# A change to a kernel

A Trainium2 kernel in raw Bass. Each change is traced through the code before it is run; then its result is given, and at the end why.

## The inputs

From the reference program:

~~~python
kernel_name = 'mk_sandwich_d1_jaxref_r4_3a0c24'
~~~

The reference program's inputs, by name, type and shape:

~~~text
L0_attn_x: float32 [16, 1024, 256]
L0_attn_Wq: float32 [256, 256]
L0_attn_Wk: float32 [256, 256]
L0_attn_Wv: float32 [256, 256]
L0_attn_Wo: float32 [256, 256]
L0_attn_lambda_q1: float32 [8]
L0_attn_lambda_k1: float32 [8]
L0_attn_lambda_q2: float32 [8]
L0_attn_lambda_k2: float32 [8]
L0_attn_subln_g: float32 [16]
L0_ffn_gate_w: float32 [32, 256]
L0_ffn_gate_b: float32 [32]
L0_ffn_w1: float32 [32, 257, 1024]
L0_ffn_w2: float32 [32, 1025, 256]
~~~

## The kernel

This version passes the check below. Parts that the changes do not touch are left out, as marked.

~~~python
import math
from contextlib import ExitStack
import numpy as np
import concourse.bass as bass
from concourse import mybir
F32 = mybir.dt.float32
BF16 = mybir.dt.bfloat16
ALU = mybir.AluOpType
ACT = mybir.ActivationFunctionType
AX = mybir.AxisListType
P = 128
S, D = 1024, 256
HEADS, HD = 16, 8
QKH = 2 * HEADS
VD = 2 * HD
EXPERTS, HIDDEN, TOPK = 32, 1024, 8
TILES = S // P
KC = D // P
HALF = S // 2
# ... lines 20 to 22 left out
QUAD = 4
# ... lines 24 to 26 left out
SCALE = HD ** -0.5
EPS = 1e-5
# ... lines 29 to 47 left out
def hinted(nc, eng, first, end, slot=None):
    head = {} if slot is None else {eng.engine: slot}
    return nc.Fori(first, end, engines=(eng.engine,), hint_back_edge=True, head_slot=head)
class Build:
    def __init__(self, nc, io, batches, ctx):
        self.nc, self.io, self.B = nc, io, batches
        def shared(name, shape):
            return ctx.enter_context(nc.sbuf_tensor(name, shape, F32))
# ... lines 56 to 60 left out
        def scratch(name, shape, dtype):
            return nc.dram_tensor(name, shape, dtype).ap()
# ... lines 63 to 68 left out
        self.x1_scr = scratch("x1", (b * S, D), F32)
        self.pick_scr = scratch("picked", (b * EXPERTS, S), F32)
        self.o_scr = scratch("expert_out", (b * EXPERTS, D), F32)
    def project(self):
        nc, io, B = self.nc, self.io, self.B
        CHUNKS = 2 * KC
        RING = CHUNKS
        pairs = B // 2
        with ExitStack() as ctx:
            def sb(name, shape, dt=F32):
                return ctx.enter_context(nc.sbuf_tensor("pr_" + name, shape, dt))
            def sem(name):
                return ctx.enter_context(nc.semaphore("pr_" + name))
# ... lines 82 to 85 left out
            eps, minus_half, zeros = sb("eps", [P, TILES]), sb("minus_half", [P, TILES]), sb("zeros", [P, TILES])
            x_in = sb("x_in", [P, 2, TILES, D])
            stats, mean_var = sb("stats", [P, TILES, 6]), sb("mean_var", [P, TILES, 2])
            var, rstd = sb("var", [P, TILES]), sb("rstd", [P, TILES])
            shift, bias = sb("shift", [P, TILES]), sb("bias", [P, TILES])
# ... lines 91 to 96 left out
            ps_t = ctx.enter_context(nc.psum_tensor("pr_ps_t", [P, 2, HALF], F32))
            ps_q = ctx.enter_context(nc.psum_tensor("pr_ps_q", [P, 2, S], F32))
            ps_v = ctx.enter_context(nc.psum_tensor("pr_ps_v", [P, 2, 2 * D], F32))
            const_loaded, later_loaded, pool_set = sem("const_loaded"), sem("later_loaded"), sem("pool_set")
            ones_set, stacks_loaded = sem("ones_set"), sem("stacks_loaded")
            x_loaded = [sem("x_loaded0"), sem("x_loaded1")]
            var_done, rstd_done, xn_ready = sem("var_done"), sem("rstd_done"), sem("xn_ready")
# ... lines 104 to 110 left out
            dve_step, pool_step, passed = sem("dve_step"), sem("pool_step"), sem("passed")
# ... lines 112 to 128 left out
            def _(sp):
# ... lines 130 to 154 left out
                def batch(n, u, more):
                    if more:
                        load(n + 3, 1 - u)
                    for ch in range(CHUNKS):
                        scr = self.q_scr if ch < KC else self.k_scr
                        sp.wait_ge(part3_done, CHUNKS * n + ch + 1 + 2)
                        dst = scr[bass.ds(n * QKH, QKH)]
# ... lines 162 to 186 left out
            def _(pool):
# ... lines 188 to 194 left out
                def scale(m):
                    pool.wait_ge(var_done, m + 1)
                    nc.gpsimd.tensor_tensor(var[:], mean_var[:, :, 1], eps[:], ALU.add).then_inc(pool_step, 1)
                    pool.wait_ge(pool_step, 3 * m + 1)
                    if not (isinstance(m, int) and m == 0):
                        pool.wait_ge(xn_ready, m)
                    nc.gpsimd.tensor_tensor(rstd[:], var[:], minus_half[:], ALU.pow).then_inc(pool_step, 1)
                    pool.wait_ge(pool_step, 3 * m + 2)
                    nc.gpsimd.tensor_tensor(shift[:], mean_var[:, :, 0], rstd[:], ALU.mult).then_inc(pool_step, 1)
                    pool.wait_ge(pool_step, 3 * m + 3)
                    nc.gpsimd.tensor_tensor(bias[:], zeros[:], shift[:], ALU.subtract).then_inc(rstd_done, 1)
                def add(c, ch):
# ... lines 207 to 232 left out
            def _(act):
# ... lines 234 to 239 left out
                def normalise(m, u):
# ... lines 241 to 243 left out
                    for t in range(TILES):
                        last = nc.scalar.activation(xn[:, t], x_in[:, u, t], ACT.Identity, bias=bias[:, t:t + 1],
                                                    scale=rstd[:, t:t + 1])
# ... lines 247 to 287 left out
            def _(dve):
# ... lines 289 to 291 left out
                def statistics(m, i, u):
                    dve.wait_ge(x_loaded[u], 16 * (i + 1))
                    if not (isinstance(m, int) and m == 0):
                        dve.wait_ge(var_done, m)
                    for t in range(TILES):
                        last = nc.vector.bn_stats(stats[:, t], x_in[:, u, t])
                    last.then_inc(dve_step, 1)
                    dve.wait_ge(dve_step, m + 1)
                    if not (isinstance(m, int) and m == 0):
                        dve.wait_ge(rstd_done, m)
                    dve.sem_inc(passed, 1)
                    for t in range(TILES):
                        last = nc.vector.bn_aggr(mean_var[:, t], stats[:, t])
                    last.then_inc(var_done, 1)
# ... lines 306 to 310 left out
                def slot(n, i, u, ch, has, more, more2):
# ... lines 312 to 315 left out
                    first, second = (from_odd[:, 0], from_odd[:, 1]) if ch % 2 else (rotated[:, ch // 2, 0],
# ... lines 317 to 337 left out
            def _(pe):
                pe.sem_inc(v_done, 8)
                pe.wait_ge(const_loaded, 16 * CONSTS)
                def transposes(m, banks):
                    pe.wait_ge(xn_ready, m + 1)
                    for j in banks:
                        pe.wait_ge(t_copied, 4 * m + j - 1 + 2)
                        for t in range(4):
                            last = nc.tensor.transpose(ps_t[:, j % 2, t * P:(t + 1) * P],
                                                       xn[:, 4 * (j // KC) + t, (j % KC) * P:(j % KC + 1) * P], ident[:])
                        last.then_inc(t_done, 1)
                def slot(n, i, u, ch, has, more, more2):
# ... lines 350 to 354 left out
                    for half in range(2):
                        for k in range(KC):
                            last = nc.tensor.matmul(
# ... lines 358 to 363 left out
                    for j in range(2):
                        t = 2 * ch + j
                        for k in range(KC):
                            last = nc.tensor.matmul(
# ... lines 368 to 372 left out
    def attend(self):
        nc, io, B = self.nc, self.io, self.B
        quads = B * QKH // QUAD
        BUFS = STACK_BUFS
# ... lines 377 to 384 left out
        TRIES = QUAD * TILES
        SIDE = TRIES // 2
        BLK = 32
        BLOCKS = HALF // BLK
        loops = quads // BUFS - 1
        PE_HEAD, ACT_HEAD, DVE_HEAD = 200, 144, 192
        with ExitStack() as ctx:
            def sb(name, shape, dt=F32):
                return ctx.enter_context(nc.sbuf_tensor("at_" + name, shape, dt))
            def sem(name):
                return ctx.enter_context(nc.semaphore("at_" + name))
# ... lines 396 to 399 left out
            zeros, negated, rest = sb("zeros", [P, BLK]), sb("negated", [P, BLK]), sb("rest", [P, BLK])
# ... lines 401 to 403 left out
            second, both = sb("second", [P, BLOCKS, VD]), sb("both", [P, BLOCKS])
# ... lines 405 to 407 left out
            sixteen_eps, minus_half = sb("sixteen_eps", [P, BLOCKS]), sb("minus_half", [P, BLOCKS])
# ... lines 409 to 412 left out
            ps_m = ctx.enter_context(nc.psum_tensor("at_ps_m", [P, 2, S], F32))
            ps_o = ctx.enter_context(nc.psum_tensor("at_ps_o", [P, HALF], F32))
# ... lines 415 to 423 left out
            max_stored, attn_done, out_done = sem("max_stored"), sem("attn_done"), sem("out_done")
# ... lines 425 to 430 left out
            passed = sem("passed")
# ... lines 432 to 578 left out
            def _(act):
                act.wait_ge(lam_dots, 1)
                nc.scalar.activation(lam_exp[:], lam_dot[:], ACT.Exp).then_inc(lam_exps, 1)
                act.sem_inc(exp_done, SLOTS)
                act.sem_inc(sums_read, 1)
                def exponentials(n, u, first, end):
                    for j in range(first, end):
# ... lines 586 to 588 left out
                        nc.scalar.activation(e[:, j % E_BUFS], ps_e[:, bank(u, j)], ACT.Exp,
                                             scale=SCALE).then_inc(exp_done, 1)
                def copy_sums(n, c):
                    act.wait_ge(sums_done, GROUPS * n + TILES * (c + 1) + E_GROUPS)
                    act.wait_ge(crossed_done, 2 * n + 2)
                    nc.scalar.copy(sums[:, c], ps_o[:]).then_inc(sums_read, 1)
# ... lines 595 to 608 left out
            def _(dve):
                nc.vector.memset(largest[:], 0.0).then_inc(largest_set, 1)
                dve.wait_ge(largest_set, 1)
                dve.sem_inc(max_done, 2)
                for u in range(2):
                    dve.sem_inc(out_stored[u], 16 * QUAD)
                def maximum(m, u, j):
                    dve.wait_ge(tries_done, TRIES * m + j + 1)
                    nc.vector.reduce_max(largest[:, u % 2, j // SIDE, j % SIDE:j % SIDE + 1], ps_m[:, j % 2], AX.X).then_inc(max_done, 1)
                def turn_maxima(m, u, c):
                    dve.wait_ge(max_done, TRIES * m + SIDE * (c + 1) + 2)
# ... lines 620 to 625 left out
                def turn_out(n, u):
                    dve.wait_ge(attn_done, n + 1)
                    dve.wait_ge(out_stored[u % 2], 16 * QUAD * ((n + 2 - u % 2) // 2))
                    nc.vector.transpose(out[:, u % 2], attn_t[:].rearrange("p b s v -> p (b s v)")).then_inc(out_done, 1)
# ... lines 630 to 647 left out
                for j in range(2):
                    last = nc.vector.tensor_tensor(lam_prod[:, j], lam_in[:, 2 * j], lam_in[:, 2 * j + 1], ALU.mult)
                last.then_inc(lam_step, 1)
                dve.wait_ge(lam_step, 1)
                nc.vector.reduce_sum(lam_dot[:], lam_prod[:], AX.X).then_inc(lam_dots, 1)
                dve.wait_ge(lam_exps, 1)
                nc.vector.tensor_scalar(neg_lam[:], lam_exp[:, 1:2], lam_exp[:, 0:1], -LAMBDA_INIT, ALU.subtract,
                                        ALU.add).then_inc(lam_done, 1)
# ... lines 656 to 668 left out
            def _(pe):
                pe.sem_inc(sums_done, E_GROUPS)
                for u in range(BUFS):
                    pe.sem_inc(stacks_loaded[u], 16 * STACK_DMAS)
                def score(n, u, j):
                    c, kt, pair, half = j // 32, j // QUAD % TILES, j // 2 % 2, j % 2
# ... lines 675 to 680 left out
                def weighted_sums(i, u, g, columns):
# ... lines 682 to 689 left out
                    first = (0 if c else VD * TILES) + kt
                    for tile in range(QUAD):
                        last = nc.tensor.matmul(
# ... lines 693 to 696 left out
                    if columns.stop == HALF:
                        last.then_inc(sums_done, 1)
                def attempt(m, u, j, half):
# ... lines 700 to 703 left out
                    last = nc.tensor.matmul(ps_m[:, j % 2, half * HALF:(half + 1) * HALF],
# ... lines 705 to 707 left out
                    if half == 1:
                        last.then_inc(tries_done, 1)
# ... lines 710 to 746 left out
    def route(self):
        nc, io, B = self.nc, self.io, self.B
        merged_t = self.merged_t
        TURN = 4
        ROWS = PAIR * EXPERTS
        turns = B // TURN
        BANKS = TILES // 2
        SIDE = TILES // 2
        TRANSPOSES, MERGES = 4, 3
        TURN_USES = TURN * TRANSPOSES + 2 * MERGES
        with ExitStack() as ctx:
            def sb(name, shape, dt=F32):
                return ctx.enter_context(nc.sbuf_tensor("ro_" + name, shape, dt))
            def sem(name):
                return ctx.enter_context(nc.semaphore("ro_" + name))
            ident, wo_in, gain, gate_w, gate_b = self.ident, self.wo_in, self.gain, self.gate_w, self.gate_b
            wo = sb("wo", [P, KC, D])
            eps, minus_half, zeros = sb("eps", [P, TILES]), sb("minus_half", [P, TILES]), sb("zeros", [P, TILES])
# ... lines 765 to 771 left out
            x1 = sb("x1", [P, 2, TILES, D])
# ... lines 773 to 775 left out
            others, picked = sb("others", [ROWS, S]), sb("picked", [ROWS, 2, S])
# ... lines 777 to 781 left out
            ps_t = ctx.enter_context(nc.psum_tensor("ro_ps_t", [P, 2, HALF], F32))
            ps_l = ctx.enter_context(nc.psum_tensor("ro_ps_l", [P, S], F32))
            pool_set, wo_done, first_loaded = sem("pool_set"), sem("wo_done"), sem("first_loaded")
            attn_loaded, x_loaded = [sem("attn_loaded0"), sem("attn_loaded1")], [sem("x_loaded0"), sem("x_loaded1")]
            y_done, y_var_done, y_rstd_done = sem("y_done"), sem("y_var_done"), sem("y_rstd_done")
            z_done, x1_done, x_var_done, x_rstd_done = sem("z_done"), sem("x1_done"), sem("x_var_done"), sem("x_rstd_done")
# ... lines 788 to 793 left out
            passed, pe_passed = sem("passed"), sem("pe_passed")
# ... lines 795 to 815 left out
            def _(sp):
                for u in range(2):
                    sp.dma_start(attn[:, u], self.attn_scr[u * D:(u + 1) * D].rearrange("(k p) s -> p k s", p=P)).then_inc(
                        attn_loaded[u], 16)
                    sp.dma_start(x_in[:, u], x[u]).then_inc(x_loaded[u], 16)
                def one(i, u, y, norm, turn, gate, more=True):
                    n = TURN * i + u
                    if y and more:
                        sp.wait_ge(y_done, BANKS * (n + 1))
                        sp.dma_start(attn[:, u % 2], self.attn_scr[bass.ds((n + 2) * D, D)].rearrange(
                            "(k p) s -> p k s", p=P)).then_inc(attn_loaded[u % 2], 16)
                    if gate and u % 2 == 1:
                        q = 2 * i - 2 + u // 2
                        sp.wait_ge(picked_done, q + 1)
                        sp.dma_start(self.pick_scr[bass.ds(ROWS * q, ROWS)], picked[:, u // 2]).then_inc(
                            picked_stored[u // 2], 16)
                    if y:
                        sp.wait_ge(x1_done, 2 * (n + 1))
                        sp.dma_start(self.x1_scr[bass.ds(n * S, S)].rearrange("(t p) d -> p t d", p=P), x1[:, u % 2]).then_inc(
                            x1_stored[u % 2], 16)
                    if y and more:
                        sp.dma_start(x_in[:, u % 2], x[bass.ds(n + 2, 1)].rearrange("o p t d -> (o p) t d")).then_inc(
                            x_loaded[u % 2], 16)
                def weights_for_experts(j):
                    sp.dma_start(self.w1_first[:, j], io["w1"][j, 0:D, :].rearrange("(k p) h -> p k h", p=P)).then_inc(
                        first_loaded, 16)
                    sp.dma_start(self.w2_first[:, j], io["w2"][j, 0:HIDDEN, :].rearrange("(k p) d -> p k d", p=P)).then_inc(
# ... lines 843 to 853 left out
                for u in range(TURN):
                    one(turns, u, False, u < 1, u < 2, True)
# ... lines 856 to 860 left out
            def _(pool):
                nc.gpsimd.memset(eps[:], EPS).then_inc(pool_set, 1)
                nc.gpsimd.memset(minus_half[:], -0.5).then_inc(pool_set, 1)
                nc.gpsimd.memset(zeros[:], 0.0).then_inc(pool_set, 1)
                nc.gpsimd.memset(merged_t[:], 0.0).then_inc(pool_set, 1)
                pool.wait_ge(pool_set, 4)
                for u in range(2):
                    pool.sem_inc(x1_stored[u], 16)
                def one(i, u, y, norm, turn, gate):
                    n = TURN * i + u
                    steps = 7 * n - 1 if norm else 0
                    def scale(side, links):
                        tiles = slice(side * SIDE, (side + 1) * SIDE)
                        pool.wait_ge(y_var_done, 2 * n + side + 1)
                        nc.gpsimd.tensor_tensor(y_var[:, tiles], y_mv[:, tiles, 1], eps[:, tiles], ALU.add).then_inc(pool_step, 1)
                        pool.wait_ge(pool_step, links + 1)
                        nc.gpsimd.tensor_tensor(y_rstd[:, tiles], y_var[:, tiles], minus_half[:, tiles], ALU.pow).then_inc(
                            pool_step, 1)
                        pool.wait_ge(pool_step, links + 2)
                        nc.gpsimd.tensor_tensor(y_shift[:, tiles], y_mv[:, tiles, 0], y_rstd[:, tiles], ALU.mult).then_inc(
                            pool_step, 1)
                        pool.wait_ge(pool_step, links + 3)
                        nc.gpsimd.tensor_tensor(y_bias[:, tiles], zeros[:, tiles], y_shift[:, tiles], ALU.subtract).then_inc(
                            y_rstd_done, 1)
                    if y:
                        scale(0, steps)
                        steps = steps + 3
                    if norm:
                        pool.wait_ge(x_var_done, n)
                        nc.gpsimd.tensor_tensor(x_var[:], x_mv[:, :, 1], eps[:], ALU.add).then_inc(pool_step, 1)
                        pool.wait_ge(pool_step, steps + 1)
                        nc.gpsimd.tensor_tensor(x_rstd[:], x_var[:], minus_half[:], ALU.pow).then_inc(x_rstd_done, 1)
                        steps = steps + 1
                    if y:
                        scale(1, steps)
                        pool.wait_ge(x_loaded[u % 2], 16 * (2 * i + u // 2 + 1))
                        for side in range(2):
                            tiles = slice(side * SIDE, (side + 1) * SIDE)
                            pool.wait_ge(z_done, 2 * n + side + 1 + 2)
                            nc.gpsimd.tensor_tensor(x1[:, u % 2, tiles], x1[:, u % 2, tiles], x_in[:, u % 2, tiles],
                                                    ALU.add).then_inc(x1_done, 1)
                rounds(pool, one)
            @block.scalar
            def _(act):
                act.wait_ge(pool_set, 4)
                act.sem_inc(t_copied, 2)
                act.sem_inc(z_done, 2)
                def one(i, u, y, norm, turn, gate):
# ... lines 909 to 912 left out
                    def norm_y(side):
                        act.wait_ge(y_rstd_done, 2 * n + side + 1)
                        for t in range(side * SIDE, (side + 1) * SIDE):
                            out = nc.scalar.activation(x1[:, u % 2, t], ps_y[:, t], ACT.Identity, bias=y_bias[:, t:t + 1],
                                                       scale=y_rstd[:, t:t + 1])
                        out.then_inc(z_done, 1)
# ... lines 919 to 921 left out
                    if turn:
                        if not (isinstance(i, int) and i == 0):
# ... lines 924 to 933 left out
                    if merge:
                        act.wait_ge(t_done, use + end + 2)
                        nc.scalar.copy(merged[:], ps_t[0:ROWS, bank(i, u, end + 1), 0:D]).then_inc(t_copied, 1)
                        act.wait_ge(t_done, use + end + 3)
                        nc.scalar.copy(merged_t[:, :, :, bass.ds(PAIR * q, PAIR)],
                                       ps_t[:, bank(i, u, end + 2), 0:KC * ROWS].rearrange(
                                           "p (k b e) -> p k e b", k=KC, b=PAIR)).then_inc(t_copied, 1)
                    if gate and u % 2 == 0:
                        act.wait_ge(max_done, q + 1)
                        nc.scalar.activation(weights[:], logits[:], ACT.Exp, bias=neg_max[:], accum_out=total[:]).then_inc(
# ... lines 944 to 946 left out
            def _(dve):
                nc.vector.tensor_scalar(wo[:].rearrange("p k n -> p (k n)"), wo_in[:].rearrange("p k n -> p (k n)"),
                                        gain[:], math.sqrt(VD) * (1.0 - LAMBDA_INIT), ALU.mult, ALU.mult).then_inc(wo_done, 1)
                for j in range(2):
                    dve.sem_inc(picked_stored[j], 16)
                def one(i, u, y, norm, turn, gate):
# ... lines 953 to 955 left out
                    def y_statistics(side):
                        for bank in range(side * BANKS // 2, (side + 1) * BANKS // 2):
                            dve.wait_ge(y_done, BANKS * n + bank + 1)
                            for t in (2 * bank, 2 * bank + 1):
                                out = nc.vector.bn_stats(y_stats[:, t], ps_y[:, t])
                        out.then_inc(y_step, 1)
                        dve.wait_ge(y_step, 2 * n + side + 1)
                        dve.sem_inc(passed, 1)
                        for t in range(side * SIDE, (side + 1) * SIDE):
                            out = nc.vector.bn_aggr(y_mv[:, t], y_stats[:, t])
# ... lines 966 to 968 left out
                    if gate and u % 2 == 1:
# ... lines 970 to 977 left out
                        nc.vector.scalar_tensor_tensor(out=picked[:, u // 2], in0=others[:], scalar=inv_total[:],
                                                       in1=weights[:], op0=ALU.mult, op1=ALU.mult).then_inc(picked_done, 1)
                    if norm:
                        for side in range(2):
                            dve.wait_ge(x1_done, 2 * (n - 1) + side + 1)
                            for t in range(side * SIDE, (side + 1) * SIDE):
                                out = nc.vector.bn_stats(x_stats[:, t], x1[:, b, t])
                        out.then_inc(x_step, 1)
                        dve.wait_ge(x_step, n)
                        dve.sem_inc(passed, 1)
                        for t in range(TILES):
                            out = nc.vector.bn_aggr(x_mv[:, t], x_stats[:, t])
# ... lines 990 to 992 left out
                    if gate and u % 2 == 0:
                        dve.wait_ge(logits_done, q + 1)
                        nc.vector.tensor_scalar(logits[:], ps_l[0:ROWS], gate_b[:], None, ALU.add).then_inc(logits_read, 1)
                        dve.wait_ge(logits_read, q + 1)
                        dve.sem_inc(passed, 1)
                        nc.vector.max(out=top[:], in_=logits[:]).then_inc(gate_step, 1)
                        dve.wait_ge(gate_step, 4 * q + 1)
                        nc.vector.tensor_scalar(neg_max[:], top[:, 0:1], -1.0, None, ALU.mult).then_inc(max_done, 1)
                    if norm:
# ... lines 1002 to 1004 left out
                        for t in range(TILES):
                            out = nc.vector.tensor_scalar(xn[:, (u - 1) % TURN, t], x1[:, b, t], x_mv[:, t, 0:1],
                                                          x_rstd[:, t:t + 1], ALU.subtract, ALU.mult)
# ... lines 1008 to 1010 left out
            def _(pe):
                pe.wait_ge(wo_done, 1)
                def one(i, u, y, norm, turn, gate):
# ... lines 1014 to 1018 left out
                    def project(banks):
                        for bank in banks:
                            pe.wait_ge(z_done, 2 * n + bank // 2 + 1)
# ... lines 1022 to 1025 left out
                            out.then_inc(y_done, 1)
# ... lines 1027 to 1029 left out
                    if turn:
                        pe.wait_ge(xn_done, n - 1)
                        for j in range(TRANSPOSES):
                            pe.wait_ge(t_copied, use + j + 1)
                            for t in range(SIDE):
                                out = nc.tensor.transpose(ring[j][:, t * P:(t + 1) * P],
                                                          xn[:, (u - 2) % TURN, SIDE * (j // KC) + t, (j % KC) * P:(j % KC + 1) * P],
                                                          ident[:])
                            out.then_inc(t_done, 1)
                    if merge:
                        pe.wait_ge(picked_done, q + 1)
                        pe.wait_ge(t_copied, use + end + 1)
                        pe.sem_inc(pe_passed, 1)
                        for t in range(TILES):
                            out = nc.tensor.transpose(ring[end][:, t * ROWS:(t + 1) * ROWS],
                                                      picked[:, (u - 1) // 2, t * P:(t + 1) * P], ident[0:ROWS, 0:ROWS])
                        out.then_inc(t_done, 1)
                    if turn and u % 2 == 1:
                        pe.wait_ge(t_copied, use + TRANSPOSES + 2)
                        if not (isinstance(i, int) and i == 0):
                            pe.wait_ge(logits_read, 2 * i - 1 + u // 2)
                        for half in range(2):
                            for k in range(KC):
                                for j in range(PAIR):
                                    out = nc.tensor.matmul(
                                        ps_l[j * EXPERTS:(j + 1) * EXPERTS, half * HALF:(half + 1) * HALF], gate_w[:, k],
                                        xn_t[:, j, k, half * HALF:(half + 1) * HALF], start=(k == 0), stop=(k == KC - 1),
                                        tile_position=(0, 32 * j))
                        out.then_inc(logits_done, 1)
                    if merge:
                        pe.wait_ge(t_copied, use + end + 1 + 2)
                        for t in range(TILES):
                            for j in range(PAIR):
                                out = nc.tensor.matmul(ring[end + 1][j * EXPERTS:(j + 1) * EXPERTS, 0:D],
                                                       picked_t[:, t, j * EXPERTS:(j + 1) * EXPERTS],
# ... lines 1065 to 1067 left out
                    if merge:
                        pe.wait_ge(t_copied, use + end + 2 + 2)
                        pe.sem_inc(pe_passed, 1)
                        for k in range(KC):
                            out = nc.tensor.transpose(ring[end + 2][:, k * ROWS:(k + 1) * ROWS], merged[:, k * P:(k + 1) * P],
                                                      ident[0:ROWS, 0:ROWS])
                        out.then_inc(t_done, 1)
                rounds(pe, one)
    def experts(self):
        nc, io, B = self.nc, self.io, self.B
        merged_t = self.merged_t
        quads = EXPERTS // 4
        JC = HIDDEN // P
        with ExitStack() as ctx:
            def sb(name, shape, dt=F32):
                return ctx.enter_context(nc.sbuf_tensor("ex_" + name, shape, dt))
            def sem(name):
                return ctx.enter_context(nc.semaphore("ex_" + name))
            ident, one_hot, b1, b2 = self.ident, self.one_hot, self.b1, self.b2
            w1 = [self.w1_first, sb("w1_second", [P, 4, KC, HIDDEN])]
# ... lines 1088 to 1094 stand in the diff
            x1_loaded = sem("x1_loaded")
            w1_loaded, w2_loaded = [sem("w1_loaded0"), sem("w1_loaded1")], [sem("w2_loaded0"), sem("w2_loaded1")]
# ... lines 1097 to 1102 stand in the diff
                def load(q, u):
                    sp.wait_ge(h_done, q - 1 + 2)
                    for j in range(4):
                        sp.dma_start(w1[u][:, j], io["w1"][bass.ds(4 * q + j, 1), 0:D, :].rearrange(
                            "o (k p) h -> (o p) k h", p=P)).then_inc(w1_loaded[u], 16)
                    sp.wait_ge(o_done, q - 1 + 2)
                    for j in range(4):
                        sp.dma_start(w2[u][:, j], io["w2"][bass.ds(4 * q + j, 1), 0:HIDDEN, :].rearrange(
                            "o (k p) d -> (o p) k d", p=P)).then_inc(w2_loaded[u], 16)
                load(1, 1)
                with hinted(nc, sp, 1, quads // 2) as i:
# ... lines 1114 to 1120 stand in the diff
            def _(pool):
                with hinted(nc, pool, 0, quads // 2) as i:
                    for u in range(2):
                        q = 2 * i + u
                        pool.wait_ge(o_done, q - 1 + 2)
                        nc.gpsimd.tensor_copy(tokens[:, u], merged_t[:, :, bass.ds(4 * q, 4), :]).then_inc(staged, 1)
                        nc.gpsimd.tensor_copy(own[:, u], one_hot[:, bass.ds(4 * q, 4), :]).then_inc(staged, 1)
            @block.scalar
            def _(act):
                for u in range(2):
                    act.sem_inc(stored[u], 64)
                out_rows = self.o_scr.rearrange("(b e) d -> e b d", e=EXPERTS)
                with hinted(nc, act, 0, quads // 2) as i:
                    for u in range(2):
                        q = 2 * i + u
                        act.wait_ge(h_done, q + 1 + 2)
                        act.wait_ge(t_done, q + 1)
                        nc.scalar.activation(hidden[:], ps_h[:], ACT.Gelu).then_inc(gelu_done, 1)
                        act.wait_ge(o_copied, q + 1 + 1)
                        for j in range(4):
                            act.dma_start(out_rows[bass.ds(4 * q + j, 1)].rearrange("o b d -> (o b) d"),
                                          out[32 * j:32 * j + B, u]).then_inc(stored[u], 16)
                for u in range(2):
                    act.wait_ge(stored[u], 64 * (quads // 2) + 64)
            @block.vector
            def _(dve):
                dve.sem_inc(o_copied, 1)
                with hinted(nc, dve, 0, quads // 2) as i:
                    for u in range(2):
                        q = 2 * i + u
                        dve.wait_ge(t_done, q + 1 + 1)
                        dve.wait_ge(o_done, q + 2)
# ... lines 1153 to 1159 stand in the diff
                pe.sem_inc(o_done, 2)
                pe.sem_inc(t_done, 1)
                pe.sem_inc(w1_loaded[0], 64)
                pe.sem_inc(w2_loaded[0], 64)
                with hinted(nc, pe, 0, quads // 2) as i:
                    for u in range(2):
                        q = 2 * i + u
                        pe.wait_ge(staged, 2 * (q + 1))
                        pe.wait_ge(w1_loaded[u], 64 * (i + 1))
                        for half in range(2):
                            cols = slice(half * HALF, (half + 1) * HALF)
                            for k in range(KC + 1):
                                for j in range(4):
                                    out_j = ps_h[32 * j:32 * j + 32, cols]
                                    if k < KC:
                                        last = nc.tensor.matmul(out_j, tokens[:, u, k, j], w1[u][:, j, k, cols],
                                                                start=(k == 0), stop=False, tile_position=(0, 32 * j))
                                    else:
                                        last = nc.tensor.matmul(out_j, own[:, u, j], b1[:, cols], start=False, stop=True,
                                                                tile_position=(0, 32 * j))
                        last.then_inc(h_done, 1)
                        pe.wait_ge(gelu_done, q + 1)
                        for k in range(JC):
                            last = nc.tensor.transpose(ps_t[:, k], hidden[:, k * P:(k + 1) * P], ident[:])
                        last.then_inc(t_done, 1)
                        pe.wait_ge(t_copied, q + 1)
                        pe.wait_ge(w2_loaded[u], 64 * (i + 1))
                        pe.wait_ge(o_copied, q + 1)
                        for k in range(JC + 1):
                            for j in range(4):
                                out_j = ps_o[32 * j:32 * j + 32, 0:D]
                                if k < JC:
                                    last = nc.tensor.matmul(out_j, hidden_t[:, k, 32 * j:32 * j + 32], w2[u][:, j, k],
                                                            start=(k == 0), stop=False, tile_position=(0, 32 * j))
                                else:
                                    last = nc.tensor.matmul(out_j, own[:, u, j], b2[:], start=False, stop=True,
                                                            tile_position=(0, 32 * j))
                        last.then_inc(o_done, 1)
    def scatter(self):
        nc, io, B = self.nc, self.io, self.B
        BUFS = 4
        RING = 4
        SIDE = TILES // 2
        with ExitStack() as ctx:
            def sb(name, shape, dt=F32):
# ... lines 1205 to 1253 stand in the diff
                if turns > 1:
                    with hinted(nc, sp, 0, turns - 1) as i:
                        for u in range(BUFS):
                            store(BUFS * i + u, u)
                            load(BUFS * (i + 1) + u, u)
                            load_x1(BUFS * (i + 1) + u, u)
                for u in range(BUFS):
                    store(B - BUFS + u, u)
                for u in range(BUFS):
# ... lines 1263 to 1298 stand in the diff
                    for k in range(UNITS):
# ... lines 1300 to 1346 stand in the diff
        b = Build(nc, io, batches, ctx)
        with (nc.sbuf_tensor("q_stack", [P, STACK_BUFS, 2, 2, S], BF16) as b.q_stack,
              nc.sbuf_tensor("k_stack", [P, STACK_BUFS, 2, 2, S], BF16) as b.k_stack):
            b.project()
            b.attend()
        with (nc.sbuf_tensor("merged_t", [P, KC, EXPERTS, 32], F32) as b.merged_t,
              nc.sbuf_tensor("w1_first", [P, 4, KC, HIDDEN], F32) as b.w1_first,
              nc.sbuf_tensor("w2_first", [P, 4, HIDDEN // P, D], F32) as b.w2_first):
            b.route()
            with nc.sbuf_tensor("x1_ring", [P, 4, TILES, D], F32) as b.x1_ring:
                b.experts()
                b.scatter()
def constants():
    pos = np.arange(S, dtype=np.float32)[:, None]
    freq = np.float32(1.0) / np.float32(THETA) ** (np.float32(2.0) * np.arange(HD // 2, dtype=np.float32) / np.float32(HD))
    angle = (pos * freq).astype(np.float64)
    cos, sin = np.cos(angle).T, np.sin(angle).T
    return {
# ... lines 1365 to 1367 left out
        "one_hot": np.repeat(np.eye(EXPERTS, dtype=np.float32)[:, :, None], 32, axis=2),
# ... lines 1369 to 1373 left out
def kernel(**inputs):
# ... lines 1375 to 1377 left out
    for short in ("Wq", "Wk"):
        heads = arrays[short].reshape(D, QKH, HALF_HD, 2)
        arrays[short] = np.ascontiguousarray(heads.transpose(0, 3, 1, 2).reshape(D, D))
# ... lines 1381 to 1383 left out
    io = {name: nc.dram_tensor(f"in_{name}", a.shape, mybir.dt.from_np(a.dtype), kind="ExternalInput").ap()
          for name, a in arrays.items()}
    batches = arrays["x"].shape[0]
    io["out"] = nc.dram_tensor("out", (batches, S, D), F32, kind="ExternalOutput").ap()
    build(nc, io, batches)
    result = run_bass_kernel_spmd(nc, [{f"in_{name}": a for name, a in arrays.items()}], core_ids=[0])
    return result.results[0]["out"]
~~~

## The check

Each version is built for the chip and then run in the instruction-level simulator with its race detector on. The run must end, and the outputs must be finite and agree with the reference within bounds. A version can fail by a data race, a semaphore race, a deadlock, NaN or inf, wrong values, a read of memory that it has not written, or a refusal by the build. The simulator fills memory that was never written with NaN and refuses most reads of bytes that still belong to an earlier tile.

## Change 1, to the kernel above

~~~diff
--- before.py
+++ after.py
@@ -1088,7 +1088,7 @@
             w2 = [self.w2_first, sb("w2_second", [P, 4, JC, D])]
             tokens, own = sb("tokens", [P, 2, KC, 4, 32]), sb("own", [EXPERTS, 2, 4, 32])
             hidden, hidden_t = sb("hidden", [P, HIDDEN]), sb("hidden_t", [P, JC, P])
-            out = sb("out", [P, 2, D])
+            out, row_sum = sb("out", [P, 2, D]), sb("row_sum", [P, 1])
             ps_h = ctx.enter_context(nc.psum_tensor("ex_ps_h", [P, HIDDEN], F32))
             ps_t = ctx.enter_context(nc.psum_tensor("ex_ps_t", [P, JC, P], F32))
             ps_o = ctx.enter_context(nc.psum_tensor("ex_ps_o", [P, HALF], F32))
@@ -1097,6 +1097,7 @@
             staged, h_done, gelu_done, t_done, t_copied = (sem("staged"), sem("h_done"), sem("gelu_done"), sem("t_done"),
                                                            sem("t_copied"))
             o_done, o_copied, stored = sem("o_done"), sem("o_copied"), [sem("stored0"), sem("stored1")]
+            sum_done = sem("sum_done")
             block = ctx.enter_context(nc.Block())
             @block.sync
             def _(sp):
@@ -1114,7 +1115,7 @@
                     for u in range(2):
                         load(2 * i + u, u)
                 for n in range(4):
-                    sp.dma_start(self.x1_ring[:, n], self.x1_scr[n * S:(n + 1) * S].rearrange("(t p) d -> p t d", p=P)).then_inc(
+                    sp.dma_start(self.x1_ring[:, n], self.x1_scr[n * S:(n + 1) * S].rearrange("(p t) d -> p t d", p=P)).then_inc(
                         x1_loaded, 16)
                 sp.wait_ge(x1_loaded, 64)
             @block.gpsimd
@@ -1153,7 +1154,10 @@
                         nc.vector.tensor_copy(hidden_t[:], ps_t[:]).then_inc(t_copied, 1)
                         dve.wait_ge(o_done, q + 1 + 2)
                         dve.wait_ge(stored[u], 64 * i + 64)
-                        nc.vector.tensor_copy(out[:, u], ps_o[:, 0:D]).then_inc(o_copied, 1)
+                        nc.vector.reduce_sum(row_sum[:], ps_o[:, 0:D], AX.X).then_inc(sum_done, 1)
+                        dve.wait_ge(sum_done, q + 1)
+                        nc.vector.scalar_tensor_tensor(out=out[:, u], in0=row_sum[:].to_broadcast([P, D]), scalar=-1.0 / D,
+                                                       in1=ps_o[:, 0:D], op0=ALU.mult, op1=ALU.add).then_inc(o_copied, 1)
             @block.tensor
             def _(pe):
                 pe.sem_inc(h_done, 2)
@@ -1205,49 +1209,37 @@
                 return ctx.enter_context(nc.sbuf_tensor("sc_" + name, shape, dt))
             def sem(name):
                 return ctx.enter_context(nc.semaphore("sc_" + name))
-            eps, minus_half, zeros = sb("eps", [P, SIDE]), sb("minus_half", [P, SIDE]), sb("zeros", [P, SIDE])
-            picked, expert_out = sb("picked", [P, BUFS, S]), sb("expert_out", [P, BUFS, D])
+            minus_half, zeros = sb("minus_half", [P, SIDE]), sb("zeros", [P, 1])
+            picked, expert_out = sb("picked", [EXPERTS, BUFS, S]), sb("expert_out", [EXPERTS, BUFS, D])
             x1 = self.x1_ring
-            stats, mean_var = sb("stats", [P, SIDE, 6]), sb("mean_var", [P, RING, SIDE, 2])
-            var, rstd = sb("var", [P, SIDE]), sb("rstd", [P, RING, SIDE])
-            shift, bias = sb("shift", [P, SIDE]), sb("bias", [P, RING, SIDE])
+            stats, mean_var = sb("stats", [P, 2, SIDE, 6]), sb("mean_var", [P, 2, SIDE, 2])
+            var, rstd = sb("var", [P, 2, SIDE]), sb("rstd", [P, RING, SIDE])
             out = sb("out", [P, BUFS, TILES, D])
             ps = ctx.enter_context(nc.psum_tensor("sc_ps", [P, RING, SIDE, D], F32))
-            pool_set, cleared = sem("pool_set"), [sem("cleared0"), sem("cleared1")]
+            pool_set = sem("pool_set")
             loaded = [sem(f"loaded{u}") for u in range(BUFS)]
             x1_loaded = [sem(f"x1_loaded{u}") for u in range(BUFS)]
-            y_done, var_done, rstd_done, z_done = sem("y_done"), sem("var_done"), sem("rstd_done"), sem("z_done")
-            out_done = [sem("out_done0"), sem("out_done1")]
+            y_done, stats_done, mean_done, var_done = sem("y_done"), sem("stats_done"), sem("mean_done"), sem("var_done")
+            rstd_done, z_done, added, applied = sem("rstd_done"), sem("z_done"), sem("added"), sem("applied")
             stored = [sem(f"stored{u}") for u in range(BUFS)]
-            dve_step, pool_step, passed = sem("dve_step"), sem("pool_step"), sem("passed")
-            dst = io["out"].rearrange("b (t p) d -> b p t d", p=P)
+            sp_passed, pool_passed, pe_passed, act_passed, dve_passed = sem("sp_passed"), sem("pool_passed"), sem("pe_passed"), sem("act_passed"), sem("dve_passed")
+            dst = io["out"].rearrange("b (p t) d -> b p t d", p=P)
             turns = B // BUFS
             UNITS = 2 * BUFS
-            LEAD = 2
+            LAST = SIDE - 1
             block = ctx.enter_context(nc.Block())
-            def ahead(eng, first, second):
-                for k in range(LEAD):
-                    first(k, k)
-                if turns > 1:
-                    with hinted(nc, eng, 0, turns - 1) as i:
-                        for k in range(UNITS):
-                            first(UNITS * i + k + LEAD, (k + LEAD) % UNITS)
-                            second(i, k)
-                for k in range(UNITS):
-                    if k + LEAD < UNITS:
-                        first(UNITS * (turns - 1) + k + LEAD, k + LEAD)
-                    second(turns - 1, k)
             @block.sync
             def _(sp):
                 def load(n, u):
-                    sp.dma_start(picked[0:EXPERTS, u], self.pick_scr[bass.ds(n * EXPERTS, EXPERTS)]).then_inc(loaded[u], 16)
-                    sp.dma_start(expert_out[0:EXPERTS, u], self.o_scr[bass.ds(n * EXPERTS, EXPERTS)]).then_inc(loaded[u], 16)
+                    sp.dma_start(picked[:, u], self.pick_scr[bass.ds(n * EXPERTS, EXPERTS)]).then_inc(loaded[u], 16)
+                    sp.dma_start(expert_out[:, u], self.o_scr[bass.ds(n * EXPERTS, EXPERTS)]).then_inc(loaded[u], 16)
                 def load_x1(n, u):
-                    sp.dma_start(x1[:, u], self.x1_scr[bass.ds(n * S, S)].rearrange("(t p) d -> p t d", p=P)).then_inc(
+                    sp.dma_start(x1[:, u], self.x1_scr[bass.ds(n * S, S)].rearrange("(p t) d -> p t d", p=P)).then_inc(
                         x1_loaded[u], 16)
                 def store(n, u):
-                    for half in range(2):
-                        sp.wait_ge(out_done[half], 2 * (n + 1))
+                    sp.wait_ge(added, 2 * (n + 1))
+                    sp.sem_inc(sp_passed, 1)
+                    sp.wait_ge(applied, 2 * (n + 1) + RING)
                     sp.dma_start(dst[bass.ds(n, 1)].rearrange("o p t d -> (o p) t d"), out[:, u]).then_inc(stored[u], 16)
                 for u in range(BUFS):
                     load(u, u)
@@ -1263,36 +1255,36 @@
                     sp.wait_ge(stored[u], 16 * (turns + 1))
             @block.gpsimd
             def _(pool):
-                nc.gpsimd.memset(eps[:], EPS).then_inc(pool_set, 1)
                 nc.gpsimd.memset(minus_half[:], -0.5).then_inc(pool_set, 1)
                 nc.gpsimd.memset(zeros[:], 0.0).then_inc(pool_set, 1)
-                pool.wait_ge(pool_set, 3)
-                nc.gpsimd.memset(expert_out[P // 2:P], 0.0).then_inc(cleared[1], 1)
-                nc.gpsimd.memset(picked[P // 2:P], 0.0).then_inc(cleared[1], 1)
-                pool.wait_ge(cleared[1], 2)
+                pool.wait_ge(pool_set, 2)
+                for u in range(BUFS):
+                    pool.sem_inc(x1_loaded[u], 16)
                 def scale(m, k):
-                    r = k % RING
                     pool.wait_ge(var_done, m + 1)
-                    nc.gpsimd.tensor_tensor(var[:], mean_var[:, r, :, 1], eps[:], ALU.add).then_inc(pool_step, 1)
-                    pool.wait_ge(pool_step, 3 * m + 1)
-                    nc.gpsimd.tensor_tensor(rstd[:, r], var[:], minus_half[:], ALU.pow).then_inc(pool_step, 1)
-                    pool.wait_ge(pool_step, 3 * m + 2)
-                    nc.gpsimd.tensor_tensor(shift[:], mean_var[:, r, :, 0], rstd[:, r], ALU.mult).then_inc(pool_step, 1)
-                    pool.wait_ge(pool_step, 3 * m + 3)
-                    nc.gpsimd.tensor_tensor(bias[:, r], zeros[:], shift[:], ALU.subtract).then_inc(rstd_done, 1)
-                def residual(i, k):
-                    m, u, t = UNITS * i + k, k // 2, k % 2 * SIDE
-                    if k % 2 == 0:
-                        pool.wait_ge(x1_loaded[u], 16 * (i + 1))
+                    nc.gpsimd.tensor_tensor(rstd[:, k % RING], var[:, k % 2], minus_half[:], ALU.pow).then_inc(rstd_done, 1)
+                def residual(m, i, k):
+                    u, t0 = k // 2, k % 2 * SIDE
+                    pool.wait_ge(x1_loaded[u], 16 * (i + 1))
+                    pool.sem_inc(pool_passed, 1)
                     pool.wait_ge(z_done, m + 1 + RING)
-                    nc.gpsimd.tensor_tensor(out[:, u, t], out[:, u, t], x1[:, u, t], ALU.add).then_inc(
-                        out_done[0], 1)
-                ahead(pool, scale, residual)
+                    tiles = slice(t0, t0 + LAST)
+                    nc.gpsimd.tensor_tensor(out[:, u, tiles], out[:, u, tiles], x1[:, u, tiles], ALU.add).then_inc(added, 1)
+                def unit(i, k, first=False):
+                    m = UNITS * i + k
+                    scale(m, k)
+                    if not first:
+                        residual(m - 1, i - (k == 0), (k - 1) % UNITS)
+                for k in range(UNITS):
+                    unit(0, k, k == 0)
+                if turns > 1:
+                    with hinted(nc, pool, 1, turns) as i:
+                        for k in range(UNITS):
+                            unit(i, k)
+                residual(UNITS * turns - 1, turns - 1, UNITS - 1)
             @block.scalar
             def _(act):
-                act.sem_inc(z_done, RING)
-                for u in range(BUFS):
-                    act.sem_inc(x1_loaded[u], 16)
+                act.wait_ge(pool_set, 2)
                 for u in range(BUFS):
                     act.sem_inc(stored[u], 16)
                 with hinted(nc, act, 0, turns) as i:
@@ -1300,47 +1292,75 @@
                         m, u, t0 = UNITS * i + k, k // 2, k % 2 * SIDE
                         act.wait_ge(rstd_done, m + 1)
                         if k % 2 == 0:
+                            act.sem_inc(act_passed, 1)
                             act.wait_ge(stored[u], 16 * i + 16)
-                        for t in range(SIDE):
+                        for t in range(LAST):
                             last = nc.scalar.activation(out[:, u, t0 + t], ps[:, k % RING, t], ACT.Identity,
-                                                        bias=bias[:, k % RING, t:t + 1], scale=rstd[:, k % RING, t:t + 1])
+                                                        bias=zeros[:], scale=rstd[:, k % RING, t:t + 1])
                         last.then_inc(z_done, 1)
             @block.vector
             def _(dve):
-                nc.vector.memset(expert_out[EXPERTS:P // 2], 0.0).then_inc(cleared[0], 1)
-                nc.vector.memset(picked[EXPERTS:P // 2], 0.0).then_inc(cleared[0], 1)
-                def statistics(m, k):
-                    if not (isinstance(m, int) and m == 0):
-                        dve.wait_ge(var_done, m)
+                def statistics(m, k, tiles):
+                    for t in tiles:
+                        dve.wait_ge(y_done, SIDE * m + t + 1)
+                        last = nc.vector.bn_stats(stats[:, k % 2, t], ps[:, k % RING, t])
+                    if tiles[-1] == LAST:
+                        last.then_inc(stats_done, 1)
+                def mean(m, k):
+                    dve.wait_ge(stats_done, m + 1)
+                    dve.sem_inc(dve_passed, 1)
                     for t in range(SIDE):
-                        dve.wait_ge(y_done, SIDE * m + t + 2 - t % 2)
-                        last = nc.vector.bn_stats(stats[:, t], ps[:, k % RING, t])
-                    last.then_inc(dve_step, 1)
-                    dve.wait_ge(dve_step, m + 1)
-                    dve.sem_inc(passed, 1)
-                    for t in range(SIDE):
-                        last = nc.vector.bn_aggr(mean_var[:, k % RING, t], stats[:, t])
-                    last.then_inc(var_done, 1)
-                def residual(i, k):
-                    m, u, t = UNITS * i + k, k // 2, k % 2 * SIDE + 1
-                    if k % 2 == 0:
-                        dve.wait_ge(x1_loaded[u], 16 * (i + 1))
-                    dve.wait_ge(z_done, m + 1 + RING)
-                    nc.vector.tensor_tensor(out[:, u, t:t + 3], out[:, u, t:t + 3], x1[:, u, t:t + 3], ALU.add).then_inc(
-                        out_done[1], 1)
-                ahead(dve, statistics, residual)
+                        last = nc.vector.bn_aggr(mean_var[:, k % 2, t], stats[:, k % 2, t])
+                    last.then_inc(mean_done, 1)
+                def variance(m, k):
+                    dve.wait_ge(mean_done, m + 1)
+                    nc.vector.tensor_scalar(var[:, k % 2], mean_var[:, k % 2, :, 1], EPS, None, ALU.add).then_inc(var_done, 1)
+                def apply(m, i, k):
+                    u, t = k // 2, k % 2 * SIDE + LAST
+                    dve.wait_ge(rstd_done, m + 1)
+                    dve.sem_inc(dve_passed, 1)
+                    dve.wait_ge(x1_loaded[u], 16 * (i + 1))
+                    dve.sem_inc(dve_passed, 1)
+                    dve.wait_ge(stored[u], 16 * i + 16)
+                    nc.vector.scalar_tensor_tensor(out=out[:, u, t], in0=ps[:, k % RING, LAST],
+                                                   scalar=rstd[:, k % RING, LAST:LAST + 1], in1=x1[:, u, t],
+                                                   op0=ALU.mult, op1=ALU.add).then_inc(applied, 1)
+                def unit(i, k, before=2):
+                    m = UNITS * i + k
+                    if before > 0:
+                        mean(m - 1, k - 1)
+                    statistics(m, k, (0, 1))
+                    if before > 0:
+                        variance(m - 1, k - 1)
+                    statistics(m, k, (2, 3))
+                    if before > 1:
+                        apply(m - 2, i - (k < 2), (k - 2) % UNITS)
+                for k in range(UNITS):
+                    unit(0, k, k)
+                if turns > 1:
+                    with hinted(nc, dve, 1, turns) as i:
+                        for k in range(UNITS):
+                            unit(i, k)
+                m = UNITS * turns - 1
+                mean(m, UNITS - 1)
+                apply(m - 1, turns - 1, UNITS - 2)
+                variance(m, UNITS - 1)
+                apply(m, turns - 1, UNITS - 1)
             @block.tensor
             def _(pe):
-                for j in range(2):
-                    pe.wait_ge(cleared[j], 2)
+                pe.sem_inc(z_done, RING)
+                pe.sem_inc(applied, RING)
                 with hinted(nc, pe, 0, turns) as i:
                     for k in range(UNITS):
                         m, u, t0 = UNITS * i + k, k // 2, k % 2 * SIDE
                         if k % 2 == 0:
                             pe.wait_ge(loaded[u], 32 * (i + 1))
                         pe.wait_ge(z_done, m + 1)
+                        pe.sem_inc(pe_passed, 1)
+                        pe.wait_ge(applied, m + 1)
                         for t in range(SIDE):
-                            nc.tensor.matmul(ps[:, k % RING, t], picked[:, u, (t0 + t) * P:(t0 + t + 1) * P],
+                            nc.tensor.matmul(ps[:, k % RING, t],
+                                             picked[:, u].rearrange("e (p t) -> e t p", t=TILES)[:, t0 + t],
                                              expert_out[:, u], start=True, stop=True).then_inc(y_done, 1)
 def build(nc, io, batches):
     with ExitStack() as ctx:
~~~

### Trace

1. Hunks in order.
 - experts: adds `row_sum` [P,1] and the semaphore `sum_done`.
 - The four `x1_ring` loads change from `(t p)` to `(p t)`.
 - DVE replaces the `ps_o` copy by `reduce_sum`, a wait, and `scalar_tensor_tensor` into `out[:, u]`.
 - scatter buffers: `picked` and `expert_out` shrink to 32 partitions; `stats`, `mean_var` and `var` get two slots; `shift` and `bias` go; `zeros` becomes [P,1].
 - scatter semaphores: `cleared`, `out_done`, `dve_step` and `pool_step` go; `stats_done`, `mean_done`, `added`, `applied` and the passed ones arrive.
 - sp: row layout `(p t)`; stores wait on `added` and `applied`.
 - Pool: one pow per unit, and three-tile residual adds.
 - ACT: three tiles per unit, with zero bias.
 - DVE: per-tile `y_done` waits, split mean and variance, and `apply` on tile 3.
 - PE: K=32, strided stationary operand, an added `applied` wait.

2. Is the centring in experts right? Each `ps_o` row is one (expert, batch) pair, and the new line yields ps_o - row_sum/D. A weighted sum of centred rows has zero mean, so `z = y * rstd` needs no shift, and `bias=zeros[:]` suits it. The fused instruction has one PSUM tensor input (`in1`); `in0` is SBUF. That keeps the Trainium skill's PSUM page, which allows VectorE at most one PSUM tensor input.

3. Is `row_sum` ordered? Within q, `dve.wait_ge(sum_done, q + 1)` separates write from read: 1 at q=0, 4 at q=3, 8 at q=7. For the next write, DVE waits `o_done >= q+1+2`. PE reaches that increment for q+1 only after `pe.wait_ge(o_copied, q + 1)` with q raised by one, which needs the fused instruction of q finished. `o_copied` still rises once per q. Closed both ways.

4. Does the row permutation match everywhere? x1_scr holds rows in natural order, since its writer views them as `(t p)` on both sides. The ring now holds row 8p+t at [p,t]. The stationary operand takes `"e (p t) -> e t p"` with t=8, so tile T gives column 8p+T on output partition p. `dst` uses `b (p t) d`. Rows 0, 1 and 1023 land at [0,0], [0,1] and [127,7] on all three. It agrees.

5. Who writes the narrower buffers first? Both loads fill all 32 partitions, and PE waits `32 * (i + 1)`, two DMAs of 16. The clearing memsets served rows 32 to 127, which no longer exist. `minus_half` and `zeros` are set before Pool's wait of 2, and ACT waits 2 as well. EPS is now an immediate in `variance`. Nothing unwritten is read here.

6. Ring reuse. Unit m uses ps slot m%4. PE starts with `z_done` and `applied` at 4, so m=0..3 pass. At m=4 it waits for 5 on each, meaning ACT and DVE finished unit 0; at m=7 it waits 8, meaning unit 3. The `rstd` slot has four entries and the write of m follows `var_done`, which follows PE's m, which follows both readers of m-4. Closed.

7. Two-slot DVE buffers. `statistics(m)` overwrites stats of m-2; `variance(m-2)` in unit m-1 already waited `mean_done >= m-1`. `mean(m)` in unit m+1 overwrites mean_var of m-2, read by `variance(m-2)`; `apply(m-2)` in unit m waited `rstd_done >= m-1`, which follows that read and Pool's read of `var`. For m=2 that is `rstd_done >= 1`. These hold.

8. Deadlock? DVE in unit 4 needs PE unit 4, which needs `applied` 5, hence apply(0), issued at the end of unit 2. ACT needs `rstd_done`, and Pool needs `var_done` of m, issued in DVE unit m+1 before apply(m-1). At the tail DVE runs mean(m), apply(m-1), variance(m), apply(m), with every producer earlier. Stores follow `added` 2(n+1) and `applied` 2(n+1)+4: for n=0, 2 and 6. No cycle. `x1_loaded` gets Pool's 16 first; the DMA that raises it again is issued only after units that used it.

9. PSUM geometry. `ps` is [P,4,4,256] F32: a tile is 1 KiB per partition, so a 2 KiB bank holds two tiles. In slot 0, tiles 0 and 1 are bank 0, tiles 2 and 3 bank 1. Every access covers all 128 partitions, so all four quadrants.

10. Can DVE read a bank while PE still writes it? The removed wait was `SIDE * m + t + 2 - t % 2`: 2, 2, 4, 4 for m=0, so the second tile of a bank was written before either read. The new wait is `SIDE * m + t + 1`: 1, 2, 3, 4. PE issues four matmuls with no wait between them:
`nc.tensor.matmul(ps[:, k % RING, t], ... ).then_inc(y_done, 1)`
The increment of t=0 lets `bn_stats(stats[:, k % 2, t], ps[:, k % RING, t])` read bank 0 while the matmul of t=1 writes the other half of bank 0. Unit 0 already has this, and every odd tile repeats it. The columns are disjoint, but the PSUM page of the Trainium skill states that a TensorE write and a VectorE read of one bank and quadrant collide whatever the address, and that the hardware does not arbitrate. Neither `z_done` nor `applied` helps, since both guard the previous use of the slot. No line orders the pair.

11. The other end of the unit. ACT after `rstd_done >= m+1` reads tiles 0 to 2; DVE's `apply` after the same count reads tile 3. Tiles 2 and 3 share a bank, with no order between the two engines. By the same page, read against read also collides. The previous version left this reading to ACT alone.

12. Weighing. Layout, centring, slot reuse and counts close. The bank pair of step 10 is open from the first unit: an early read becomes ready exactly as the next matmul into that bank starts, unless DVE is still busy elsewhere. Step 11 adds a second unordered pair. A bank conflict is expected to be the first report; the remaining doubt is whether the detector works at bank granularity.

Verdict before the run: it fails with a data race (chance of passing: 24 in 100).

### Result

The version failed with a data race.

~~~text
PsumBankConflict: PSUM bank conflict (core 0): DVE READ(sc_ps) and the earlier PE WRITE(sc_ps) both use PSUM bank 0, partitions 0-31, and nothing orders them: the earlier instruction is PE instruction #33842 and engine DVE is only synchronized with PE instructions through #33841.
Prior Instruction I-13257 :  PE Matmult out=[dt.float32@sc_ps_set+256:[[4096, 128], [1, 256]]] in=[dt.float32@sc_expert_out_set:[[1024, 32], [1, 256]], dt.float32@sc_picked_set+1:[[4096, 32], [8, 128]]] start_tensor_calc=True stop_tensor_calc=True tile_size=(32, 128) tile_position=(0, 0)  update:S[sc_y_done]++1
Current Instruction I-12763 : DVE BNStats wait:S[sc_y_done]>=1 out=[dt.float32@sc_stats_set:[[48, 128], [1, 6]]] in=[dt.float32@sc_ps_set:[[4096, 128], [1, 256]]] 
~~~

## Trying a fix

Step 10 names this fault: the DVE BNStats with `sc_y_done>=1` reads bank 0 while PE instruction #33842 writes offset 256 (tile 1), DVE being synchronized only through #33841. The wait needs the pair's count. Step 11's unordered ACT and DVE reads of tiles 2 and 3 need mending too.

~~~diff
--- before.py
+++ after.py
@@ -1303,5 +1303,5 @@
                 def statistics(m, k, tiles):
                     for t in tiles:
-                        dve.wait_ge(y_done, SIDE * m + t + 1)
+                        dve.wait_ge(y_done, SIDE * m + t + 2 - t % 2)
                         last = nc.vector.bn_stats(stats[:, k % 2, t], ps[:, k % RING, t])
                     if tiles[-1] == LAST:
@@ -1318,5 +1318,5 @@
                 def apply(m, i, k):
                     u, t = k // 2, k % 2 * SIDE + LAST
-                    dve.wait_ge(rstd_done, m + 1)
+                    dve.wait_ge(z_done, m + 1 + RING)
                     dve.sem_inc(dve_passed, 1)
                     dve.wait_ge(x1_loaded[u], 16 * (i + 1))
~~~

Waits of 2, 2, 4, 4 cover both matmuls of a bank. `z_done` at m+1+4 puts `apply` after ACT's reads of unit m and, through ACT's own wait, after `rstd_done`. The new risk is a cycle, but ACT's unit m needs neither `apply(m)` nor anything that DVE issues after it. The slot arguments of steps 6 and 7 stay transitively. A second fault hidden by the early stop remains possible. Chance of passing: 86 in 100.

The patched version passed the check.

The run confirms that the two changed waits together pass the check; the patched version was not run on a chip. They cure the fault. No run tested the `z_done` hunk alone, so its need rests on the stated bank rule. Given up are reading a bank's first tile before its second is written, and `apply` running beside ACT's reads of the same unit. The PE side could instead raise `y_done` once per bank, with DVE's counts changed to match; no run tried that.

## Why change 1 failed

The rule, from the Trainium skill's PSUM page: two different engines may not access one PSUM bank and quadrant at once, reads against reads included, whatever the addresses.

Before the change, `SIDE * m + t + 2 - t % 2` let DVE read only once both tiles of a bank were written, and `ps` was read after the statistics by ACT alone.

A run on a chip would go wrong if the accesses overlap: the page reports `PSUM_COLLISION`, status 1004 and wrong read data. Not run on a chip.

The trace in hindsight. The forecast was right. Step 10 decided it, with the very pair of accesses that the message names. Step 4's "`(t p)` on both sides" rests partly on a left-out line, since the view `x` that feeds `x_in` is not printed; the patched version keeps that layout and agrees with the reference. Step 11's second pair, ACT on tile 2 beside DVE on tile 3, is ordered in the patched version, where `apply` waits on `z_done`; the failing run did not report it. Step 12's doubt about bank granularity is settled: the message speaks of a bank and a range of partitions, although the two accesses use disjoint columns.

To carry over. When a wait on a per-matmul count is loosened to read PSUM tiles earlier, or a second engine takes over one tile, check which tiles share a 2 KiB bank and that every other engine's access to that bank in the same 32-partition quadrants is ordered, even on disjoint columns.
